# Post-layernorm block: SiLU attention, then FP4-quantised gated feed-forward

A Trainium2 kernel in raw Bass, and a series of changes to it. Each change is traced through the code, then its result is given.

Five engine streams run side by side and are ordered only by semaphores; the `link` helper orders neighbouring operations on one engine through `vec_order` or `pool_order`. Sixteen steps `s` each handle one 512-column query chunk (`s // G`) and one group of four heads (`s % G`). The tensor engine writes scores to PSUM banks 0 to 5 and accumulates attention times V in bank `AV`, the scalar engine applies SiLU, and the vector engine stages `k_now` and `q_now` and adds each masked sum into `zT` in `take_av`. From step `G` on, each turn also carries the 128-token tile `s - G` through layer norm, the FP4 feed-forward and the last norm by way of bank `POST`, and the sync engine stores `rows.x2`. The counts `av_taken` and `out_written` start with an increment from a memset, and their waits include it.

## The reference

~~~python
import numpy as np
import jax
import jax.numpy as jnp
def _softmax(x, axis=-1):
    return jax.nn.softmax(x, axis=axis)
def _gelu(x):
    return jax.nn.gelu(x, approximate=True)
def _silu(x):
    return jax.nn.silu(x)
def _sigmoid(x):
    return jax.nn.sigmoid(x)
def _layernorm(x, axis=-1, eps=1e-05):
    m = jnp.mean(x, axis=axis, keepdims=True)
    v = jnp.var(x, axis=axis, keepdims=True)
    return (x - m) / jnp.sqrt(v + eps)
def _scatter_add(tgt, idx, src, axis=0):
    return tgt.at[idx].add(src)
def _segment_sum(src, seg, n):
    return jax.ops.segment_sum(src, seg, n)
kernel_name = 'mk_seq_postln_d1_jaxref_r8_78047f'
def setup_inputs(seed: int=0):
    np.random.seed(seed)
    _w = jnp.asarray
    def _L0_attn_setup():
        import jax, jax.numpy as jnp
        import numpy as np
        D_MODEL = 128
        NUM_HEADS = 16
        HEAD_DIM = D_MODEL // NUM_HEADS
        LN_EPS = 1e-05
        def _layernorm(x, gamma, beta):
            mu = jnp.mean(x, axis=-1, keepdims=True)
            var = jnp.mean(jnp.square(x - mu), axis=-1, keepdims=True)
            return (x - mu) * jax.lax.rsqrt(var + LN_EPS) * gamma + beta
        key = jax.random.key(seed)
        ks = jax.random.split(key, 7)
        B, S, D = (2, 256, D_MODEL)
        x = jax.random.normal(ks[0], (B, S, D), dtype=jnp.float32)
        lim1 = 1.0 / np.sqrt(D)
        W1 = jax.random.uniform(ks[1], (D, 4 * D), minval=-lim1, maxval=lim1, dtype=jnp.float32)
        b1 = jax.random.uniform(ks[2], (4 * D,), minval=-lim1, maxval=lim1, dtype=jnp.float32)
        W2 = jax.random.uniform(ks[3], (D, D), minval=-lim1, maxval=lim1, dtype=jnp.float32)
        b2 = jax.random.uniform(ks[4], (D,), minval=-lim1, maxval=lim1, dtype=jnp.float32)
        gamma = jnp.ones((D,), dtype=jnp.float32)
        beta = jnp.zeros((D,), dtype=jnp.float32)
        return {'x': x, 'W1': W1, 'b1': b1, 'W2': W2, 'b2': b2, 'gamma': gamma, 'beta': beta}
    _L0_attn_in = _L0_attn_setup()
    def _L0_ffn_setup():
        import jax, jax.numpy as jnp
        import numpy as np
        BLOCK = 16
        _GRID = jnp.array([0.0, 0.5, 1.0, 1.5, 2.0, 3.0, 4.0, 6.0], dtype=jnp.float32)
        _MID = jnp.array([0.25, 0.75, 1.25, 1.75, 2.5, 3.5, 5.0], dtype=jnp.float32)
        def fp4_quant_dequant(x):
            shape = x.shape
            xb = x.reshape(shape[:-1] + (shape[-1] // BLOCK, BLOCK))
            scale = jnp.max(jnp.abs(xb), axis=-1, keepdims=True) / 6.0
            scale = jnp.maximum(scale, jnp.float32(1e-12))
            xn = xb / scale
            idx = jnp.searchsorted(_MID, jnp.abs(xn))
            q = _GRID[idx] * jnp.sign(xn) * scale
            return q.reshape(shape)
        def fp4_linear(x, w):
            xq = fp4_quant_dequant(x)
            wq = fp4_quant_dequant(w)
            return jnp.einsum('bsk,nk->bsn', xq, wq)
        key = jax.random.key(seed)
        k1, k2, k3, k4 = jax.random.split(key, 4)
        H, I = (128, 352)
        x = jax.random.normal(k1, (4, 512, H), dtype=jnp.float32)
        w_gate = jax.random.normal(k2, (I, H), dtype=jnp.float32) * 0.02
        w_up = jax.random.normal(k3, (I, H), dtype=jnp.float32) * 0.02
        w_down = jax.random.normal(k4, (H, I), dtype=jnp.float32) * 0.02
        return {'x': x, 'w_gate': w_gate, 'w_up': w_up, 'w_down': w_down}
    _L0_ffn_in = _L0_ffn_setup()
    _d = {'L0_attn_x': _L0_attn_in['x'], 'L0_attn_W1': _L0_attn_in['W1'], 'L0_attn_b1': _L0_attn_in['b1'], 'L0_attn_W2': _L0_attn_in['W2'], 'L0_attn_b2': _L0_attn_in['b2'], 'L0_attn_gamma': _L0_attn_in['gamma'], 'L0_attn_beta': _L0_attn_in['beta'], 'L0_ffn_w_gate': _L0_ffn_in['w_gate'], 'L0_ffn_w_up': _L0_ffn_in['w_up'], 'L0_ffn_w_down': _L0_ffn_in['w_down']}
    _x0 = _d['L0_attn_x']
    _d['L0_attn_x'] = jax.random.normal(jax.random.fold_in(jax.random.key(seed), 1), (1, 2048, 128), dtype=_x0.dtype)
    del _x0
    return _d
def reference(L0_attn_x, L0_attn_W1, L0_attn_b1, L0_attn_W2, L0_attn_b2, L0_attn_gamma, L0_attn_beta, L0_ffn_w_gate, L0_ffn_w_up, L0_ffn_w_down):
    def _L0_attn_ref(x, W1, b1, W2, b2, gamma, beta):
        import jax, jax.numpy as jnp
        import numpy as np
        D_MODEL = 128
        NUM_HEADS = 16
        HEAD_DIM = D_MODEL // NUM_HEADS
        LN_EPS = 1e-05
        def _layernorm(x, gamma, beta):
            mu = jnp.mean(x, axis=-1, keepdims=True)
            var = jnp.mean(jnp.square(x - mu), axis=-1, keepdims=True)
            return (x - mu) * jax.lax.rsqrt(var + LN_EPS) * gamma + beta
        B, S, D = x.shape
        H, Dh = (NUM_HEADS, HEAD_DIM)
        x_proj = jax.nn.silu(x @ W1 + b1)
        u, v, q, k = jnp.split(x_proj, 4, axis=-1)
        qh = q.reshape(B, S, H, Dh)
        kh = k.reshape(B, S, H, Dh)
        vh = v.reshape(B, S, H, Dh)
        scores = jnp.einsum('bqhd,bkhd->bhqk', qh, kh)
        attn = jax.nn.silu(scores) / S
        av = jnp.einsum('bhqk,bkhd->bqhd', attn, vh).reshape(B, S, D)
        y = _layernorm(av * u, gamma, beta) @ W2 + b2
        return y
    def _L0_ffn_ref(x, w_gate, w_up, w_down):
        import jax, jax.numpy as jnp
        import numpy as np
        BLOCK = 16
        _GRID = jnp.array([0.0, 0.5, 1.0, 1.5, 2.0, 3.0, 4.0, 6.0], dtype=jnp.float32)
        _MID = jnp.array([0.25, 0.75, 1.25, 1.75, 2.5, 3.5, 5.0], dtype=jnp.float32)
        def fp4_quant_dequant(x):
            shape = x.shape
            xb = x.reshape(shape[:-1] + (shape[-1] // BLOCK, BLOCK))
            scale = jnp.max(jnp.abs(xb), axis=-1, keepdims=True) / 6.0
            scale = jnp.maximum(scale, jnp.float32(1e-12))
            xn = xb / scale
            idx = jnp.searchsorted(_MID, jnp.abs(xn))
            q = _GRID[idx] * jnp.sign(xn) * scale
            return q.reshape(shape)
        def fp4_linear(x, w):
            xq = fp4_quant_dequant(x)
            wq = fp4_quant_dequant(w)
            return jnp.einsum('bsk,nk->bsn', xq, wq)
        gate = fp4_linear(x, w_gate)
        y = fp4_linear(x, w_up)
        h = jax.nn.silu(gate) * y
        return fp4_linear(h, w_down)
    x = L0_attn_x
    x = _layernorm(x + _L0_attn_ref(x, L0_attn_W1, L0_attn_b1, L0_attn_W2, L0_attn_b2, L0_attn_gamma, L0_attn_beta), axis=-1)
    x = _layernorm(x + _L0_ffn_ref(x, L0_ffn_w_gate, L0_ffn_w_up, L0_ffn_w_down), axis=-1)
    return x
_drawn_inputs = setup_inputs
def setup_inputs(seed=0):
    import zlib
    import numpy as np
    out = dict(_drawn_inputs(seed))
    spreads = {'L0_attn_gamma': (1.0, 0.2), 'L0_attn_beta': (0.0, 0.1)}
    factors = {'L0_ffn_w_gate': 5.591, 'L0_ffn_w_up': 5.341, 'L0_ffn_w_down': 5.36}
    for name, (base, spread) in spreads.items():
        noise = np.random.default_rng([zlib.crc32(name.encode()), seed]).standard_normal(out[name].shape)
        drawn = base * np.exp(spread * noise) if base else spread * noise
        out[name] = jnp.asarray(drawn.astype(out[name].dtype))
    for name, factor in factors.items():
        out[name] = (out[name] * factor).astype(out[name].dtype)
    return out
~~~

## The kernel

This version passes the check below.

~~~python
from contextlib import ExitStack
import concourse.bass as bass
from concourse import mybir
F32 = mybir.dt.float32
BF16 = mybir.dt.bfloat16
U32 = mybir.dt.uint32
ALU = mybir.AluOpType
ACT = mybir.ActivationFunctionType
AX_X = mybir.AxisListType.X
P = 128
EPS = 1e-5
BLOCK = 16
FP4_MAX = 6.0
SCALE_MIN = 1e-12
JUST_BELOW = 1.0 - 2.0 ** -22
EXPONENT = 0x7F800000
Q_TERMS = (0, 0, 1, 1, 0, 2)
K_TERMS = (0, 1, 0, 1, 2, 0)
class Count:
    def __init__(self, sem):
        self.sem, self.base, self.n = sem, 0, 0
    def next(self):
        self.n += 1
        return self.base + self.n
    def enter(self, i, first, per_turn):
        self.start, self.per_turn = self.base + self.n, per_turn
        self.base, self.n = (i - first) * per_turn + self.start, 0
    def leave(self, turns):
        assert self.n == self.per_turn, (self.n, self.per_turn)
        self.base, self.n = self.start + turns * self.per_turn, 0
def build(nc, x, W1, b1, W2, b2, gamma, beta, w_gate, w_up, w_down, out):
    _, S, D = x.shape
    FF = w_gate.shape[0]
    HD = 8
    H = D // HD
    CH = 512
    NCH = S // CH
    KT = S // P
    TPC = CH // P
    G = 4
    J = H // G
    STEPS = NCH * G
    SLOTS = H // 2
    TERMS = len(Q_TERMS)
    ROWS = TERMS * HD
    RING = 4
    SB = 3
    LAG = 2
    FT = [(0, P), (P, P), (2 * P, FF - 2 * P)]
    NBF = FF // BLOCK
    NBD = D // BLOCK
    assert D == P and G == TPC and STEPS == KT and len(FT) == 3
    x_v = x[0].rearrange("(t p) d -> p t d", p=P)
    out_v = out[0].rearrange("(t p) d -> p t d", p=P)
    with ExitStack() as ctx:
        def sb(name, shape, dt=F32):
            return ctx.enter_context(nc.sbuf_tensor(name, shape, dt))
        def sem(name):
            return ctx.enter_context(nc.semaphore(name))
        def dram(name, shape, dt):
            return nc.dram_tensor(name, shape, dt, kind="Internal").ap()
        ps = ctx.enter_context(nc.psum_tensor("ps", [P, 8, CH], F32))
        AV, POST = 6, 7
        ident = sb("ident", [P, P])
        mean_mat = sb("mean_mat", [P, P])
        ones_row = sb("ones_row", [1, P])
        half_mask = sb("half_mask", [P, 2])
        group_mask = sb("group_mask", [P, G])
        minus_half = sb("minus_half", [P, 2])
        eps_col = sb("eps_col", [P, 2])
        x_sb = sb("x_sb", [P, KT, D])
        w1_sb = sb("w1_sb", [D, 4 * D])
        b1_col = sb("b1_col", [P, 4])
        b1v_row = sb("b1v_row", [1, D])
        w2_sb = sb("w2_sb", [D, D])
        b2_row = sb("b2_row", [1, D])
        gamma_col = sb("gamma_col", [P, 1])
        beta_col = sb("beta_col", [P, 1])
        beta_mat = sb("beta_mat", [P, P])
        w2_gamma = sb("w2_gamma", [D, D])
        w2_centred = sb("w2_centred", [D, D])
        y_bias = sb("y_bias", [P, D])
        wgate_n = sb("wgate_n", [P, 3, D])
        wup_n = sb("wup_n", [P, 3, D])
        wdown_n = sb("wdown_n", [P, FF])
        wgate_t = sb("wgate_t", [D, FF])
        wup_t = sb("wup_t", [D, FF])
        wdown_t = sb("wdown_t", [P, 3, D])
        xT = sb("xT", [D, S])
        feat = sb("feat", [P, 2, CH])
        resid = sb("resid", [P, CH])
        parts = sb("parts", [P, 2, 3, CH], BF16)
        uT = sb("uT", [P, S])
        v_sb = sb("v_sb", [P, KT, D])
        k_stack = sb("k_stack", [2 * ROWS, SLOTS, S], BF16)
        q_stack = sb("q_stack", [2 * ROWS, SLOTS, S], BF16)
        k_now = sb("k_now", [2 * ROWS, 2, S], BF16)
        q_now = sb("q_now", [2 * ROWS, 2, 2, 2, CH], BF16)
        attn = sb("attn", [P, RING, 2, 2, CH])
        zT = sb("zT", [P, S])
        k_scratch = dram("k_scratch", [3, D, S], BF16)
        q_scratch = dram("q_scratch", [3, D, S], BF16)
        class Rows:
            def __init__(self, k, W):
                self.W = W
                self.zu = sb(f"zu{k}", [P, W, P])
                self.stats = sb(f"stats{k}", [P, W, 6])
                self.mv = sb(f"mv{k}", [P, 3, W, 2])
                self.ve = sb(f"ve{k}", [P, W])
                self.rstd = sb(f"rstd{k}", [P, 3, W])
                self.x1p = sb(f"x1p{k}", [P, W, D])
                self.x1 = sb(f"x1{k}", [P, W, D])
                self.amax = sb(f"amax{k}", [P, W * NBF])
                self.scale = sb(f"scale{k}", [P, W * NBF])
                self.rscale = sb(f"rscale{k}", [P, W * NBF])
                self.xn = sb(f"xn{k}", [P, W * FF])
                self.magic = sb(f"magic{k}", [P, W * FF])
                self.xqT = sb(f"xqT{k}", [P, W, P])
                self.gate = sb(f"gate{k}", [P, W, FF])
                self.hqT = sb(f"hqT{k}", [P, W, 3, P])
                self.x2 = sb(f"x2{k}", [P, W, D])
        rows = Rows(0, 1)
        consts_ready = sem("consts_ready")
        x_loaded = [sem(f"x_loaded{c}") for c in range(NCH)]
        w1_loaded, w_loaded = sem("w1_loaded"), sem("w_loaded")
        head_mm = sem("head_mm")
        xT_ready = sem("xT_ready")
        head_act = sem("head_act")
        split_done = sem("split_done")
        parts_written = sem("parts_written")
        stacked = [sem(f"stacked{n}") for n in range(2 * NCH)]
        k_staged, q_staged = sem("k_staged"), sem("q_staged")
        scores_ready, attn_ready = sem("scores_ready"), sem("attn_ready")
        av_done, av_taken = sem("av_done"), sem("av_taken")
        prep_mm, prep_act, prep_vec = sem("prep_mm"), sem("prep_act"), sem("prep_vec")
        w2_ready, wq_ready = sem("w2_ready"), sem("wq_ready")
        vec_order, pool_order = sem("vec_order"), sem("pool_order")
        zu_ready, y_ready = sem("zu_ready"), sem("y_ready")
        var_ready, rstd_ready = sem("var_ready"), sem("rstd_ready")
        xq_ready, xqT_made, xqT_ready = sem("xq_ready"), sem("xqT_made"), sem("xqT_ready")
        gate_made, gate_ready, up_made = sem("gate_made"), sem("gate_ready"), sem("up_made")
        hq_ready, hqT_made, hqT_ready = sem("hq_ready"), sem("hqT_made"), sem("hqT_ready")
        down_made, x2_ready, out_written = sem("down_made"), sem("x2_ready"), sem("out_written")
        HEAD = []
        for c in range(NCH):
            HEAD += [("xT", c, c % 2), ("k", c, 2 + c % 2)]
            if c == 0:
                HEAD.append(("q", 0, 4))
            HEAD.append(("v", c, 5 + c % 2))
        head_no = {job[:2]: n for n, job in enumerate(HEAD)}
        ACT_JOBS = [job[:2] for job in HEAD if job[0] != "xT"]
        SPLITS = [job for job in ACT_JOBS if job[0] in "kq"] + [("q", c) for c in range(1, NCH)]
        split_no = {job: n for n, job in enumerate(SPLITS)}
        head_last_in_bank = {}
        for job in HEAD:
            head_last_in_bank[job[2]] = job[:2]
        PREP = [("u", 0), ("q", 1), ("u", 1), ("q", 2), ("u", 2), ("q", 3), ("u", 3),
                ("w2", 0), ("gate", 0), ("up", 0), ("down", 0)]
        PREP_ACT = [n for n, job in enumerate(PREP) if job[0] in "uq"]
        block = ctx.enter_context(nc.Block())
        @block.sync
        def _(sp):
            sp.dma_start(x_sb[:, 0:TPC, :], x_v[:, 0:TPC, :]).then_inc(x_loaded[0], 16)
            sp.dma_start(w1_sb[:, :], W1).then_inc(w1_loaded, 16)
            with nc.allow_non_contiguous_dma(reason="512 biases onto partitions"):
                sp.dma_start(b1_col[:, :], b1.rearrange("(c p) -> p c", p=P)).then_inc(w1_loaded, 16)
            sp.dma_start(b1v_row[:, :], b1[D:2 * D].rearrange("(a n) -> a n", a=1)).then_inc(w1_loaded, 16)
            for c in range(1, NCH):
                tiles = slice(c * TPC, (c + 1) * TPC)
                sp.dma_start(x_sb[:, tiles, :], x_v[:, tiles, :]).then_inc(x_loaded[c], 16)
            def stack(n):
                kind, c = SPLITS[n]
                scratch, to, terms = ((k_scratch, k_stack, K_TERMS) if kind == "k"
                                      else (q_scratch, q_stack, Q_TERMS))
                cols = slice(c * CH, (c + 1) * CH)
                sp.wait_ge(split_done, n + 1)
                sp.dma_start(scratch[:, :, cols].rearrange("t f n -> f t n"),
                             parts[:, n % 2, :, :]).then_inc(parts_written, 16)
                sp.wait_ge(parts_written, 16 * (n + 1))
                for half in range(2):
                    for t, part in enumerate(terms):
                        r = half * ROWS + t * HD
                        src = scratch[part, half * (D // 2):(half + 1) * (D // 2), cols]
                        sp.dma_start(to[r:r + HD, :, cols],
                                     src.rearrange("(s d) n -> d s n", d=HD)).then_inc(stacked[n], 16)
            for n in range(len(SPLITS)):
                if n == NCH + 1:
                    sp.dma_start(w2_sb[:, :], W2).then_inc(w_loaded, 16)
                    for row, vec in ((gamma_col, gamma), (beta_col, beta)):
                        with nc.allow_non_contiguous_dma(reason="128 values onto partitions"):
                            sp.dma_start(row[:, :], vec.rearrange("(p a) -> p a", a=1)).then_inc(w_loaded, 16)
                    sp.dma_start(b2_row[:, :], b2.rearrange("(a n) -> a n", a=1)).then_inc(w_loaded, 16)
                    for to, w in ((wgate_n, w_gate), (wup_n, w_up)):
                        for i, (f0, fn) in enumerate(FT):
                            sp.dma_start(to[0:fn, i, :], w[f0:f0 + fn, :]).then_inc(w_loaded, 16)
                    sp.dma_start(wdown_n[:, :], w_down).then_inc(w_loaded, 16)
                stack(n)
            def store(tile, n):
                sp.wait_ge(x2_ready, n + 1)
                sp.dma_start(out_v[:, bass.ds(tile, 1), :], rows.x2[:, :, :]).then_inc(out_written, 16)
            with sp.Fori(G, STEPS) as s:
                store(s - G, s - G)
            for tile in range(STEPS - G, STEPS):
                store(tile, tile)
            sp.wait_ge(out_written, 16 * (STEPS + 1))
        W_LOADS = 11 * 16
        @block.gpsimd
        def _(pool):
            order = Count(pool_order)
            def link(ins):
                ins.then_inc(pool_order, 1)
                pool.wait_ge(pool_order, order.next())
            link(pool.memset(ident[:, :], 0.0))
            link(pool.affine_select(out=ident[:, :], in_=ident[:, :], compare_op=ALU.not_equal, fill=1.0,
                                    base=0, pattern=[[-1, P]], channel_multiplier=1))
            pool.memset(ones_row[:, :], 1.0)
            link(pool.memset(half_mask[:, :], 1.0))
            link(pool.affine_select(out=half_mask[:, 0:1], in_=half_mask[:, 0:1], compare_op=ALU.is_gt,
                                    fill=0.0, base=ROWS, pattern=[[0, 1]], channel_multiplier=-1))
            link(pool.affine_select(out=half_mask[:, 1:2], in_=half_mask[:, 1:2], compare_op=ALU.is_ge,
                                    fill=0.0, base=-ROWS, pattern=[[0, 1]], channel_multiplier=1))
            pool.memset(mean_mat[:, :], 1.0 / D)
            pool.memset(minus_half[:, :], -0.5)
            pool.memset(eps_col[:, :], EPS)
            link(pool.memset(group_mask[:, :], 1.0 / S))
            for j in range(J):
                m = group_mask[32 * j:32 * j + 32, :]
                link(pool.affine_select(out=m, in_=m, compare_op=ALU.is_ge, fill=0.0, base=0,
                                        pattern=[[-HD, G]], channel_multiplier=1))
                link(pool.affine_select(out=m, in_=m, compare_op=ALU.is_ge, fill=0.0, base=HD - 1,
                                        pattern=[[HD, G]], channel_multiplier=-1))
            pool.memset(beta_mat[:, :], 1.0).then_inc(consts_ready, 1)
            def inverse_deviation(which, n):
                W = rows.W
                pool.wait_ge(var_ready, n * 3 + which + 1)
                link(pool.tensor_tensor(rows.ve[:, :], rows.mv[:, which, :, 1], eps_col[:, 0:W], ALU.add))
                pool.tensor_tensor(rows.rstd[:, which, :], rows.ve[:, :], minus_half[:, 0:W],
                                   ALU.pow).then_inc(rstd_ready, 1)
            with pool.Fori(0, STEPS) as tile:
                order.enter(tile, 0, 3)
                for which in range(3):
                    inverse_deviation(which, tile)
                order.leave(STEPS)
        @block.tensor
        def _(pe):
            def mm(to, lhsT, rhs, start=True, stop=True):
                return pe.matmul(to, lhsT, rhs, start=start, stop=stop, skip_group_check=True)
            def project(bank, col, c):
                return mm(ps[:, bank, :], w1_sb[:, col:col + D], xT[:, c * CH:(c + 1) * CH])
            COL = {"u": 0, "v": D, "q": 2 * D, "k": 3 * D}
            pe.wait_ge(consts_ready, 1)
            last_in_bank = {}
            for kind, c, bank in HEAD:
                if bank in last_in_bank:
                    k2, c2 = last_in_bank[bank]
                    if k2 == "xT":
                        pe.wait_ge(xT_ready, c2 + 1)
                    else:
                        pe.wait_ge(head_act, ACT_JOBS.index((k2, c2)) + 1)
                last_in_bank[bank] = (kind, c)
                if kind == "xT":
                    pe.wait_ge(x_loaded[c], 16)
                    for i in range(TPC):
                        last = pe.transpose(ps[:, bank, i * P:(i + 1) * P], x_sb[:, c * TPC + i, :], ident[:, :])
                else:
                    pe.wait_ge(xT_ready, c + 1)
                    if (kind, c) == ("k", 0):
                        pe.wait_ge(w1_loaded, 48)
                    if kind == "v":
                        for i in range(TPC):
                            to = ps[:, bank, i * P:(i + 1) * P]
                            t = (c * TPC + i) * P
                            mm(to, xT[:, t:t + P], w1_sb[:, D:2 * D], stop=False)
                            last = mm(to, ones_row[:, :], b1v_row[:, :], start=False)
                    else:
                        last = project(bank, COL[kind], c)
                last.then_inc(head_mm, 1)
            def scores(s, i, first):
                if i % TPC == 0:
                    pe.wait_ge(k_staged, s * TPC + (i // TPC + 1))
                if i == 0:
                    pe.wait_ge(q_staged, s + 1)
                    if first:
                        pe.wait_ge(head_act, len(ACT_JOBS))
                for a in range(2):
                    n = 2 * i + a
                    before = n - SB if n >= SB else max(m for m in range(2 * KT) if m % SB == n) - 2 * KT
                    if not (first and before < 0):
                        pe.wait_ge(attn_ready, s * (2 * KT) + before + 1)
                    for half in range(2):
                        last = mm(ps[:, 2 * (n % SB) + half, :], k_now[:, a, i * P:(i + 1) * P],
                                  q_now[:, bass.ds(s % 2, 1), a, half, :])
                    last.then_inc(scores_ready, 1)
            def times_v(s, i, wait_for_bank):
                pe.wait_ge(attn_ready, s * (2 * KT) + 2 * i + 2)
                if i == 0 and wait_for_bank:
                    pe.wait_ge(av_taken, s + 1)
                for j in (0, 2, 1, 3):
                    last = mm(ps[32 * j:32 * j + 32, AV, :], v_sb[:, i, 32 * j:32 * j + 32],
                              attn[:, i % RING, j % 2, j // 2, :], start=(i == 0), stop=(i == KT - 1))
                last.then_inc(av_done, 1)
            def prepare(n):
                kind, c = PREP[n]
                if n:
                    before = n - 1
                    if before in PREP_ACT:
                        pe.wait_ge(prep_act, PREP_ACT.index(before) + 1)
                    else:
                        pe.wait_ge(prep_vec, before - len(PREP_ACT) + 1)
                if kind in "uq":
                    last = project(POST, COL[kind], c)
                elif kind == "w2":
                    pe.wait_ge(w2_ready, 1)
                    mm(ps[:, POST, 0:D], mean_mat[:, :], w2_gamma[:, :])
                    mm(ps[:, POST, D:2 * D], beta_mat[:, :], w2_sb[:, :], stop=False)
                    last = mm(ps[:, POST, D:2 * D], ones_row[:, :], b2_row[:, :], start=False)
                elif kind == "down":
                    pe.wait_ge(wq_ready, 3)
                    for i, (f0, fn) in enumerate(FT):
                        last = pe.transpose(ps[0:fn, POST, i * P:(i + 1) * P], wdown_n[:, f0:f0 + fn], ident[:, :])
                else:
                    pe.wait_ge(wq_ready, 1 if kind == "gate" else 2)
                    src = wgate_n if kind == "gate" else wup_n
                    for i, (f0, fn) in enumerate(FT):
                        last = pe.transpose(ps[:, POST, f0:f0 + fn], src[0:fn, i, :], ident[0:fn, 0:fn])
                last.then_inc(prep_mm, 1)
            def post(piece, n):
                if piece == "y":
                    pe.wait_ge(zu_ready, n + 1)
                    pe.transpose(ps[:, POST, 0:P], rows.zu[:, 0, :], ident[:, :])
                    last, done = mm(ps[:, POST, P:2 * P], rows.zu[:, 0, :], w2_centred[:, :]), y_ready
                elif piece == "xqT":
                    pe.wait_ge(xq_ready, n + 1)
                    last, done = pe.transpose(ps[:, POST, 0:P], rows.xn[:, 0:D], ident[:, :]), xqT_made
                elif piece == "gate":
                    pe.wait_ge(xqT_ready, n + 1)
                    last, done = mm(ps[:, POST, 0:FF], rows.xqT[:, 0, :], wgate_t[:, :]), gate_made
                elif piece == "up":
                    pe.wait_ge(gate_ready, n + 1)
                    last, done = mm(ps[:, POST, 0:FF], rows.xqT[:, 0, :], wup_t[:, :]), up_made
                elif piece == "hqT":
                    pe.wait_ge(hq_ready, n + 1)
                    for i, (f0, fn) in enumerate(FT):
                        last = pe.transpose(ps[0:fn, POST, i * P:(i + 1) * P], rows.xn[:, f0:f0 + fn], ident[:, :])
                    done = hqT_made
                else:
                    pe.wait_ge(hqT_ready, n + 1)
                    for i, (f0, fn) in enumerate(FT):
                        last = mm(ps[:, POST, 0:D], rows.hqT[0:fn, 0, i, :], wdown_t[0:fn, i, :],
                                  start=(i == 0), stop=(i == 2))
                    done = down_made
                last.then_inc(done, 1)
            POST_AT = {4: "y", 8: "xqT", 9: "gate", 11: "up", 14: "hqT", 15: "down"}
            def step(s, first, with_post):
                for i in range(KT):
                    scores(s, i, first)
                    if i >= LAG:
                        times_v(s, i - LAG, not first)
                    elif not first:
                        times_v(s - 1, KT - LAG + i, False)
                    if first and 1 <= i <= len(PREP):
                        prepare(i - 1)
                    if with_post and i in POST_AT:
                        post(POST_AT[i], s - G)
            step(0, True, False)
            with pe.Fori(1, G) as s:
                step(s, False, False)
            with pe.Fori(G, STEPS) as s:
                step(s, False, True)
            for i in range(KT - LAG, KT):
                times_v(STEPS - 1, i, False)
            for tile in range(STEPS - G, STEPS):
                for piece in POST_AT.values():
                    post(piece, tile)
        @block.scalar
        def _(act):
            def silu(to, frm, **kw):
                return act.activation(to, frm, ACT.Silu, **kw)
            def project(kind, c, bank):
                if kind == "u":
                    return silu(uT[:, c * CH:(c + 1) * CH], ps[:, bank, :], bias=b1_col[:, 0:1])
                n = split_no[(kind, c)]
                if n >= 2:
                    act.wait_ge(split_done, n - 1)
                return silu(feat[:, n % 2, :], ps[:, bank, :],
                            bias=b1_col[:, 2:3] if kind == "q" else b1_col[:, 3:4])
            for kind, c, bank in HEAD:
                if kind == "xT":
                    continue
                act.wait_ge(head_mm, head_no[(kind, c)] + 1)
                if kind == "v":
                    last = silu(v_sb[:, c * TPC:(c + 1) * TPC, :].rearrange("p t d -> p (t d)"), ps[:, bank, :])
                else:
                    last = project(kind, c, bank)
                last.then_inc(head_act, 1)
            def gate(n):
                act.wait_ge(gate_made, n + 1)
                silu(rows.gate[:, 0, :], ps[:, POST, 0:FF]).then_inc(gate_ready, 1)
            def step(s, first, with_post):
                for i in range(KT):
                    for a in range(2):
                        n = 2 * i + a
                        act.wait_ge(scores_ready, s * (2 * KT) + n + 1)
                        if a == 0 and not (first and i < RING):
                            act.wait_ge(av_done, s * KT + (i - RING + 1))
                        b = 2 * (n % SB)
                        silu(attn[:, i % RING, a, :, :], ps[:, b:b + 2, :]).then_inc(attn_ready, 1)
                    if first and i >= 2 and i - 2 in PREP_ACT:
                        kind, c = PREP[i - 2]
                        act.wait_ge(prep_mm, i - 1)
                        project(kind, c, POST).then_inc(prep_act, 1)
                    if with_post and i == 10:
                        gate(s - G)
            step(0, True, False)
            with act.Fori(1, G) as s:
                step(s, False, False)
            with act.Fori(G, STEPS) as s:
                step(s, False, True)
            for tile in range(STEPS - G, STEPS):
                gate(tile)
        @block.vector
        def _(dve):
            order = Count(vec_order)
            def link(ins):
                ins.then_inc(vec_order, 1)
                dve.wait_ge(vec_order, order.next())
            def split(kind, c):
                n = split_no[(kind, c)]
                if ("xT", c) in head_no and (kind, c) in head_no:
                    dve.wait_ge(head_act, ACT_JOBS.index((kind, c)) + 1)
                else:
                    dve.wait_ge(prep_act, PREP_ACT.index(PREP.index((kind, c))) + 1)
                if n >= 2:
                    dve.wait_ge(parts_written, 16 * (n - 1))
                f, p = feat[:, n % 2, :], parts[:, n % 2, :, :]
                link(dve.tensor_copy(p[:, 0, :], f))
                link(dve.tensor_tensor(resid[:, :], f, p[:, 0, :], ALU.subtract))
                link(dve.tensor_copy(p[:, 1, :], resid[:, :]))
                dve.tensor_tensor(p[:, 2, :], resid[:, :], p[:, 1, :], ALU.subtract).then_inc(split_done, 1)
            k_by_group = k_stack[:, :, :].rearrange("r (a g) n -> r a g n", g=G)
            q_by_group = q_stack[:, :, :].rearrange("r (a g) n -> r a g n", g=G)
            def stage_k(c, g):
                cols = slice(c * CH, (c + 1) * CH)
                dve.tensor_copy(k_now[:, :, cols], k_by_group[:, :, bass.ds(g, 1), cols]).then_inc(k_staged, 1)
            def stage_q(parity, chunk, g):
                for half in range(2):
                    last = dve.tensor_scalar(q_now[:, bass.ds(parity, 1), :, half, :],
                                             q_by_group[:, :, bass.ds(g, 1), bass.ds(chunk * CH, CH)],
                                             half_mask[0:2 * ROWS, half:half + 1], None, ALU.mult)
                last.then_inc(q_staged, 1)
            def fp4(src, dst, nparts, nb, r):
                amax, scale, rscale = (t[0:nparts, 0:nb] for t in (r.amax, r.scale, r.rscale))
                wide = lambda t: t.unsqueeze(2).broadcast_to([nparts, nb, BLOCK])
                xn = r.xn[0:nparts, 0:nb * BLOCK].rearrange("p (b k) -> p b k", k=BLOCK)
                flat = r.xn[0:nparts, 0:nb * BLOCK]
                magic = r.magic[0:nparts, 0:nb * BLOCK]
                magic3 = magic.rearrange("p (b k) -> p b k", k=BLOCK)
                link(dve.tensor_reduce(amax, src, AX_X, ALU.max, apply_absolute_value=True))
                link(dve.tensor_scalar(scale, amax, 1.0 / FP4_MAX, SCALE_MIN, ALU.mult, ALU.max))
                link(dve.reciprocal(rscale, scale))
                link(dve.scalar_tensor_tensor(out=xn, in0=src, scalar=JUST_BELOW, in1=wide(rscale),
                                              op0=ALU.mult, op1=ALU.mult))
                link(dve.tensor_scalar(magic.bitcast(U32), flat.bitcast(U32), EXPONENT, None, ALU.bitwise_and))
                link(dve.tensor_scalar(magic, magic, 1.0, 1.5 * 2.0 ** 22, ALU.max, ALU.mult))
                link(dve.tensor_tensor(flat, flat, magic, ALU.add))
                link(dve.tensor_tensor(flat, flat, magic, ALU.subtract))
                return dve.tensor_tensor(dst, xn, wide(scale), ALU.mult)
            def take_av(s):
                dve.wait_ge(av_done, (s + 1) * KT)
                dve.wait_ge(av_taken, s + 1)
                z = zT[:, bass.ds((s // G) * CH, CH)]
                dve.scalar_tensor_tensor(out=z, in0=ps[:, AV, :], scalar=group_mask[:, bass.ds(s % G, 1)], in1=z,
                                         op0=ALU.mult, op1=ALU.add).then_inc(av_taken, 1)
            def norm(src, dst, which, n, r, done=None):
                dve.bn_stats(r.stats[:, 0, :], src)
                dve.drain()
                dve.bn_aggr(r.mv[:, which, 0, :], r.stats[:, 0, :]).then_inc(var_ready, 1)
                dve.wait_ge(rstd_ready, n * 3 + which + 1)
                if dst is not None:
                    return dve.tensor_scalar(dst, src, r.mv[:, which, 0, 0:1], r.rstd[:, which, 0:1],
                                             ALU.subtract, ALU.mult)
            def gate_by_u(n, r, taken):
                tok = bass.ds(n * P, P)
                dve.wait_ge(av_taken, taken + 1)
                dve.tensor_tensor(r.zu[:, 0, :], zT[:, tok], uT[:, tok], ALU.mult).then_inc(zu_ready, 1)
            def first_norms(n, r):
                dve.wait_ge(y_ready, n + 1)
                norm(ps[:, POST, 0:P], None, 0, n, r)
                link(dve.scalar_tensor_tensor(out=r.x1p[:, 0, :], in0=ps[:, POST, P:2 * P],
                                              scalar=r.rstd[:, 0, 0:1], in1=x_sb[:, bass.ds(n, 1), :],
                                              op0=ALU.mult, op1=ALU.add))
                link(norm(r.x1p[:, 0, :], r.x1[:, 0, :], 1, n, r))
                x1 = r.x1[:, 0, :].rearrange("p (b k) -> p b k", k=BLOCK)
                xq = r.xn[:, 0:D].rearrange("p (b k) -> p b k", k=BLOCK)
                fp4(x1, xq, P, NBD, r).then_inc(xq_ready, 1)
            def copy_xqT(n, r):
                dve.wait_ge(xqT_made, n + 1)
                dve.tensor_copy(r.xqT[:, 0, :], ps[:, POST, 0:P]).then_inc(xqT_ready, 1)
            def hidden(n, r):
                dve.wait_ge(gate_ready, n + 1)
                dve.wait_ge(up_made, n + 1)
                link(dve.tensor_tensor(r.gate[:, 0, :], r.gate[:, 0, :], ps[:, POST, 0:FF], ALU.mult))
                h = r.gate[:, 0, :].rearrange("p (b k) -> p b k", k=BLOCK)
                hq = r.xn[:, 0:FF].rearrange("p (b k) -> p b k", k=BLOCK)
                fp4(h, hq, P, NBF, r).then_inc(hq_ready, 1)
            def copy_hqT(n, r):
                dve.wait_ge(hqT_made, n + 1)
                dve.tensor_copy(r.hqT[:, 0, 0:2, :].rearrange("p t n -> p (t n)"), ps[:, POST, 0:2 * P])
                fn = FT[2][1]
                dve.tensor_copy(r.hqT[0:fn, 0, 2, :], ps[0:fn, POST, 2 * P:3 * P]).then_inc(hqT_ready, 1)
            def last_norm(n, r):
                dve.wait_ge(down_made, n + 1)
                link(dve.tensor_tensor(r.x1p[:, 0, :], ps[:, POST, 0:D], r.x1[:, 0, :], ALU.add))
                dve.wait_ge(out_written, 16 * (n + 1))
                norm(r.x1p[:, 0, :], r.x2[:, 0, :], 2, n, r).then_inc(x2_ready, 1)
            dve.memset(zT[:, :], 0.0).then_inc(av_taken, 1)
            dve.memset(rows.x2[:, :, :], 0.0).then_inc(out_written, 16)
            def copy_xT(c):
                dve.wait_ge(head_mm, head_no[("xT", c)] + 1)
                dve.tensor_copy(xT[:, c * CH:(c + 1) * CH], ps[:, c % 2, :]).then_inc(xT_ready, 1)
            def wait_stacked(kind, c):
                dve.wait_ge(stacked[split_no[(kind, c)]], 16 * 2 * TERMS)
            copy_xT(0)
            split("k", 0)
            copy_xT(1)
            split("q", 0)
            split("k", 1)
            copy_xT(2)
            wait_stacked("q", 0)
            dve.wait_ge(consts_ready, 1)
            stage_q(0, 0, 0)
            wait_stacked("k", 0)
            stage_k(0, 0)
            split("k", 2)
            copy_xT(3)
            wait_stacked("k", 1)
            stage_k(1, 0)
            split("k", 3)
            for c in (2, 3):
                wait_stacked("k", c)
                stage_k(c, 0)
            def stage_next_k(s, c):
                dve.wait_ge(scores_ready, s * (2 * KT) + 2 * TPC * (c + 1))
                stage_k(c, (s + 1) % G)
            def stage_next_q(s):
                stage_q((s + 1) % 2, ((s + 1) % STEPS) // G, (s + 1) % G)
            dve.wait_ge(w_loaded, W_LOADS)
            link(dve.tensor_scalar(w2_gamma[:, :], w2_sb[:, :], gamma_col[:, 0:1], None, ALU.mult))
            dve.tensor_scalar(beta_mat[:, :], beta_mat[:, :], beta_col[:, 0:1], None, ALU.mult).then_inc(w2_ready, 1)
            stage_next_q(0)
            split("q", 1)
            for w in (wgate_n, wup_n):
                blocks = w[:, 0:2, :].rearrange("p t (b k) -> p (t b) k", k=BLOCK)
                link(fp4(blocks, blocks, P, 2 * NBD, rows))
                fn = FT[2][1]
                blocks = w[0:fn, 2, :].rearrange("p (b k) -> p b k", k=BLOCK)
                fp4(blocks, blocks, fn, NBD, rows).then_inc(wq_ready, 1)
            stage_next_k(0, 0)
            blocks = wdown_n[:, :].rearrange("p (b k) -> p b k", k=BLOCK)
            fp4(blocks, blocks, P, NBF, rows).then_inc(wq_ready, 1)
            split("q", 2)
            stage_next_k(0, 1)
            split("q", 3)
            nv = len(PREP_ACT)
            dve.wait_ge(prep_mm, nv + 1)
            dve.tensor_tensor(w2_centred[:, :], w2_gamma[:, :], ps[:, POST, 0:D], ALU.subtract)
            link(dve.tensor_copy(y_bias[:, :], ps[:, POST, D:2 * D]))
            dve.tensor_tensor(x_sb[:, :, :], x_sb[:, :, :], y_bias[:, :].unsqueeze(1).broadcast_to([P, KT, D]),
                              ALU.add).then_inc(prep_vec, 1)
            for n, to in enumerate((wgate_t, wup_t)):
                dve.wait_ge(prep_mm, nv + 2 + n)
                dve.tensor_copy(to[:, :], ps[:, POST, 0:FF]).then_inc(prep_vec, 1)
            stage_next_k(0, 2)
            dve.wait_ge(prep_mm, nv + 4)
            dve.tensor_copy(wdown_t[:, 0:2, :].rearrange("p t n -> p (t n)"), ps[:, POST, 0:2 * P])
            fn = FT[2][1]
            dve.tensor_copy(wdown_t[0:fn, 2, :], ps[0:fn, POST, 2 * P:3 * P]).then_inc(prep_vec, 1)
            stage_next_k(0, 3)
            for c in range(1, NCH):
                wait_stacked("q", c)
            with dve.Fori(1, G) as s:
                stage_next_q(s)
                take_av(s - 1)
                for c in range(TPC):
                    stage_next_k(s, c)
            LINKS = 2 + 8 + 1 + 8 + 1
            with dve.Fori(G, STEPS) as s:
                order.enter(s, G, LINKS)
                n = s - G
                stage_next_q(s)
                take_av(s - 1)
                gate_by_u(n, rows, s)
                stage_next_k(s, 0)
                first_norms(n, rows)
                stage_next_k(s, 1)
                copy_xqT(n, rows)
                hidden(n, rows)
                stage_next_k(s, 2)
                copy_hqT(n, rows)
                last_norm(n, rows)
                stage_next_k(s, 3)
                order.leave(STEPS - G)
            take_av(STEPS - 1)
            for n in range(STEPS - G, STEPS):
                gate_by_u(n, rows, STEPS)
                first_norms(n, rows)
                copy_xqT(n, rows)
                hidden(n, rows)
                copy_hqT(n, rows)
                last_norm(n, rows)
_INS = ["L0_attn_x", "L0_attn_W1", "L0_attn_b1", "L0_attn_W2", "L0_attn_b2", "L0_attn_gamma", "L0_attn_beta",
        "L0_ffn_w_gate", "L0_ffn_w_up", "L0_ffn_w_down"]
def kernel(**inputs):
    import numpy as np
    import concourse.bacc as bacc
    from concourse.bass_utils import run_bass_kernel_spmd
    nc = bacc.Bacc("TRN2", target_bir_lowering=False, num_devices=1)
    arrays, args = {}, []
    for name in _INS:
        a = np.ascontiguousarray(inputs[name])
        arrays[f"in_{name}"] = a
        args.append(nc.dram_tensor(f"in_{name}", a.shape, mybir.dt.from_np(a.dtype), kind="ExternalInput").ap())
    shape = inputs["L0_attn_x"].shape
    out = nc.dram_tensor("out", shape, F32, kind="ExternalOutput").ap()
    build(nc, *args, out)
    r = run_bass_kernel_spmd(nc, [arrays], core_ids=[0])
    return r.results[0]["out"]
~~~

## The check

Each version is built for the chip and then run in the instruction-level simulator with its race detector on. The run must end, and the outputs must be finite and agree with the reference within bounds. A version can fail by a data race (a PSUM bank conflict among them), a semaphore race, a deadlock, NaN or inf, wrong values, a read of memory that it has not written, or a refusal by the build. The simulator fills memory that was never written with NaN and refuses most reads of bytes that still belong to an earlier tile.

## Change 1, to the kernel above

~~~diff
--- before.py
+++ after.py
@@ -202,7 +202,7 @@
                 store(s - G, s - G)
             for tile in range(STEPS - G, STEPS):
                 store(tile, tile)
-            sp.wait_ge(out_written, 16 * (STEPS + 1))
+            sp.wait_ge(out_written, 16 * STEPS)
         W_LOADS = 11 * 16
         @block.gpsimd
         def _(pool):
@@ -221,7 +221,6 @@
                                     fill=0.0, base=-ROWS, pattern=[[0, 1]], channel_multiplier=1))
             pool.memset(mean_mat[:, :], 1.0 / D)
             pool.memset(minus_half[:, :], -0.5)
-            pool.memset(eps_col[:, :], EPS)
             link(pool.memset(group_mask[:, :], 1.0 / S))
             for j in range(J):
                 m = group_mask[32 * j:32 * j + 32, :]
@@ -233,7 +232,7 @@
             def inverse_deviation(which, n):
                 W = rows.W
                 pool.wait_ge(var_ready, n * 3 + which + 1)
-                link(pool.tensor_tensor(rows.ve[:, :], rows.mv[:, which, :, 1], eps_col[:, 0:W], ALU.add))
+                link(pool.tensor_scalar(rows.ve[:, :], rows.mv[:, which, :, 1], 1.0, EPS, ALU.mult, ALU.add))
                 pool.tensor_tensor(rows.rstd[:, which, :], rows.ve[:, :], minus_half[:, 0:W],
                                    ALU.pow).then_inc(rstd_ready, 1)
             with pool.Fori(0, STEPS) as tile:
@@ -294,7 +293,7 @@
             def times_v(s, i, wait_for_bank):
                 pe.wait_ge(attn_ready, s * (2 * KT) + 2 * i + 2)
                 if i == 0 and wait_for_bank:
-                    pe.wait_ge(av_taken, s + 1)
+                    pe.wait_ge(av_taken, s)
                 for j in (0, 2, 1, 3):
                     last = mm(ps[32 * j:32 * j + 32, AV, :], v_sb[:, i, 32 * j:32 * j + 32],
                               attn[:, i % RING, j % 2, j // 2, :], start=(i == 0), stop=(i == KT - 1))
@@ -467,7 +466,7 @@
                 return dve.tensor_tensor(dst, xn, wide(scale), ALU.mult)
             def take_av(s):
                 dve.wait_ge(av_done, (s + 1) * KT)
-                dve.wait_ge(av_taken, s + 1)
+                dve.wait_ge(av_taken, s)
                 z = zT[:, bass.ds((s // G) * CH, CH)]
                 dve.scalar_tensor_tensor(out=z, in0=ps[:, AV, :], scalar=group_mask[:, bass.ds(s % G, 1)], in1=z,
                                          op0=ALU.mult, op1=ALU.add).then_inc(av_taken, 1)
@@ -481,7 +480,7 @@
                                              ALU.subtract, ALU.mult)
             def gate_by_u(n, r, taken):
                 tok = bass.ds(n * P, P)
-                dve.wait_ge(av_taken, taken + 1)
+                dve.wait_ge(av_taken, taken)
                 dve.tensor_tensor(r.zu[:, 0, :], zT[:, tok], uT[:, tok], ALU.mult).then_inc(zu_ready, 1)
             def first_norms(n, r):
                 dve.wait_ge(y_ready, n + 1)
@@ -511,10 +510,9 @@
             def last_norm(n, r):
                 dve.wait_ge(down_made, n + 1)
                 link(dve.tensor_tensor(r.x1p[:, 0, :], ps[:, POST, 0:D], r.x1[:, 0, :], ALU.add))
-                dve.wait_ge(out_written, 16 * (n + 1))
+                dve.wait_ge(out_written, 16 * n)
                 norm(r.x1p[:, 0, :], r.x2[:, 0, :], 2, n, r).then_inc(x2_ready, 1)
-            dve.memset(zT[:, :], 0.0).then_inc(av_taken, 1)
-            dve.memset(rows.x2[:, :, :], 0.0).then_inc(out_written, 16)
+            dve.memset(zT[:, :], 0.0)
             def copy_xT(c):
                 dve.wait_ge(head_mm, head_no[("xT", c)] + 1)
                 dve.tensor_copy(xT[:, c * CH:(c + 1) * CH], ps[:, c % 2, :]).then_inc(xT_ready, 1)
~~~

The change drops the opening increments of `av_taken` and `out_written`, with the `rows.x2` memset, lowers each wait on them by one increment, and adds `EPS` as an immediate instead of from `eps_col`. Two things are to be checked: whether the `zT` memset is ordered before `take_av(0)` reads `zT`, and whether each lowered threshold still names the `take_av` or store its waiter needs.

`dve.memset(zT[:, :], 0.0)` is the vector engine's first instruction. `copy_xT(0)` and `split("k", 0)` follow it, and each `link` there waits on `vec_order`, all ahead of `take_av(0)`. The Trainium skill, page "VectorE: DVE Perf Modes", states that a semaphore or one intervening operation removes the stale read after a write on this engine. The zeros are in `zT` when `take_av(0)` reads it, although its wait for 0 holds nothing back.

Only `take_av` now raises `av_taken`. At step `s`, `times_v` and `take_av(s)` wait for `s`, which counts `take_av(0)` to `take_av(s - 1)`. `gate_by_u` waits for `s` directly behind `take_av(s - 1)`, and for 16 in the tail, so the newest write is counted.

`last_norm(n)` waits for `16 * n`: stores 0 to `n - 1`. Store `n` needs `x2_ready` at `n + 1`, so one store is in flight at a time. The final 256 is all 16 stores. `norm` writes the whole of `rows.x2` before each one. The immediate form computes the same sum and keeps its `link`.

Verdict: it passes the check.

Result: the version passed the check.

## Change 2, to the kernel above

~~~diff
--- before.py
+++ after.py
@@ -481,7 +481,7 @@
                                              ALU.subtract, ALU.mult)
             def gate_by_u(n, r, taken):
                 tok = bass.ds(n * P, P)
-                dve.wait_ge(av_taken, taken + 1)
+                dve.wait_ge(av_taken, taken)
                 dve.tensor_tensor(r.zu[:, 0, :], zT[:, tok], uT[:, tok], ALU.mult).then_inc(zu_ready, 1)
             def first_norms(n, r):
                 dve.wait_ge(y_ready, n + 1)
~~~

The change lowers the wait on `av_taken` in `gate_by_u` from `taken + 1` to `taken`, while the `zT` memset still increments that semaphore. Two things are to be checked: whether every `take_av` that writes the columns `zT[:, tok]` is counted by the new threshold, and whether the `take_av` issued just before has completed its write to `zT` when `gate_by_u` reads it.

`av_taken` is 1 after the `zT` memset and rises by one per `take_av`. In loop turn `s`, `take_av(s - 1)` comes first and then `gate_by_u(n, rows, s)`. A threshold of `s` counts the memset and `take_av(0)` to `take_av(s - 2)`. At `s = 4` that leaves out `take_av(3)`, which writes columns `(3 // 4) * 512 = 0` to 511 of `zT`. `gate_by_u` with `n = 0` reads columns 0 to 127 of the same chunk.

`take_av(3)` has itself waited for `av_taken` at 4 before it wrote, so the wait for 4 in `gate_by_u` is already satisfied and adds no order. No `link` and no other operation stands between the two instructions. The Trainium skill, page "VectorE: DVE Perf Modes", states that the flush between vector operations does not make a read after a write on the same engine safe.

In the first turn of `dve.Fori(G, STEPS)`, `gate_by_u` reads `zT` while the write of `take_av(3)`, the fourth head group of chunk 0, is unordered against it: a data race.

Verdict: it fails with a data race.

Result: the version failed with a data race.

~~~text
RaceCondition: Single-core race (core 0)
READ(zT) without proper synchronization with prior op WRITE(zT) which is DVE instruction #128, but this READ is only synchronized with DVE instructions through #122.
Prior Instruction I-2110 : DVE TensorScalarPtr out=[dt.float32@zT_set:R[DVE_tmp_2108][[2048, 128], [1, 512]]] in=[dt.float32@ps_set+3072:[[4096, 128], [1, 512]], dt.float32@group_mask_set:R[DVE_tmp_2115][[4, 128], [1, 1]], dt.float32@zT_set:R[DVE_tmp_2108][[2048, 128], [1, 512]]] op0=AluOpType.mult reverse0=False op1=AluOpType.add reverse1=False apply_transpose=False is_tensor_scalar_addr=False is_scalar_tensor_tensor=True is_tensor_tensor_scan=False negate_second_output=False  update:S[av_taken]++1
[cut]
~~~

## Change 3, on top of change 1

~~~diff
--- before.py
+++ after.py
@@ -221,6 +221,7 @@
                                     fill=0.0, base=-ROWS, pattern=[[0, 1]], channel_multiplier=1))
             pool.memset(mean_mat[:, :], 1.0 / D)
             pool.memset(minus_half[:, :], -0.5)
+            pool.memset(eps_col[:, :], EPS)
             link(pool.memset(group_mask[:, :], 1.0 / S))
             for j in range(J):
                 m = group_mask[32 * j:32 * j + 32, :]
@@ -232,7 +233,7 @@
             def inverse_deviation(which, n):
                 W = rows.W
                 pool.wait_ge(var_ready, n * 3 + which + 1)
-                link(pool.tensor_scalar(rows.ve[:, :], rows.mv[:, which, :, 1], 1.0, EPS, ALU.mult, ALU.add))
+                link(pool.tensor_tensor(rows.ve[:, :], rows.mv[:, which, :, 1], eps_col[:, 0:W], ALU.add))
                 pool.tensor_tensor(rows.rstd[:, which, :], rows.ve[:, :], minus_half[:, 0:W],
                                    ALU.pow).then_inc(rstd_ready, 1)
             with pool.Fori(0, STEPS) as tile:
~~~

The change restores the memset of `eps_col` on the gpsimd engine and makes `inverse_deviation` add `eps_col[:, 0:W]` with `tensor_tensor` instead of adding the immediate `EPS`. Two things are to be checked: whether the unlinked `eps_col` memset is ordered before `inverse_deviation` first reads it, and whether each loop turn still makes the three `pool_order` increments that `order.enter` declares.

`pool.memset(eps_col[:, :], EPS)` carries no increment. The next instruction is `link(pool.memset(group_mask[:, :], 1.0 / S))`, which spans all 128 partitions and is waited for through `pool_order`. The Trainium skill, page "GPSIMD Engine Reference", states that each core serves its own 16 partitions of every instruction, goes to the next one after finishing its share, and that an instruction completes when all eight cores are done. When that wait passes, every core has finished its share of `eps_col`. The later `tensor_tensor` also reads each partition on the core that wrote it. The fill is ordered before the first `inverse_deviation`.

Before the loop there are 14 links: two for `ident`, three for `half_mask`, one memset and eight selects for `group_mask`. The new memset adds none. In the loop, `inverse_deviation` still wraps exactly one instruction in `link`, and three calls make the 3 that `order.enter(tile, 0, 3)` declares; turn `tile` waits for `14 + 3 * tile + 1` to `+ 3`.

With `W = 1`, `eps_col[:, 0:W]` matches the `[P, 1]` variance, which `var_ready` guards, and the sum is again variance plus `EPS`.

Verdict: it passes the check.

Result: the version passed the check.
